# A change to a kernel

A Trainium2 kernel in Tile for eight cores. Each change is traced through the code before it is run; then its result is given, and at the end why.

## The inputs

From the reference program:

~~~python
kernel_name = 'mk_macaron_d1_jaxref_r8_69a1c3'
~~~

The reference program's inputs, by name, type and shape, before any split over the cores:

~~~text
L0_attn_x: bfloat16 [4, 1024, 128]
L0_attn_Wq: bfloat16 [128, 128]
L0_attn_bq: bfloat16 [128]
L0_attn_Wk: bfloat16 [128, 128]
L0_attn_bk: bfloat16 [128]
L0_attn_Wv: bfloat16 [128, 128]
L0_attn_bv: bfloat16 [128]
L0_attn_Wq2: bfloat16 [128, 128]
L0_attn_bq2: bfloat16 [128]
L0_attn_Wk2: bfloat16 [128, 128]
L0_attn_bk2: bfloat16 [128]
L0_attn_Wv2: bfloat16 [128, 128]
L0_attn_bv2: bfloat16 [128]
L0_attn_Wo: bfloat16 [128, 128]
L0_attn_bo: bfloat16 [128]
L0_attn_gamma: bfloat16 [128]
L0_attn_beta: bfloat16 [128]
L0_ffn_gate_w: bfloat16 [8, 128]
L0_ffn_w1: bfloat16 [8, 128, 512]
L0_ffn_b1: bfloat16 [8, 512]
L0_ffn_w2: bfloat16 [8, 512, 128]
L0_ffn_b2: bfloat16 [8, 128]
~~~

## The kernel

This version passes the check below. Lines that stand in the diff are not repeated here, as marked.

~~~python
import concourse.bass as bass
import concourse.tile as tile
from concourse import mybir
from concourse.masks import make_identity
FP32 = mybir.dt.float32
BF16 = mybir.dt.bfloat16
ALU = mybir.AluOpType
# ... lines 8 to 52 stand in the diff
        for n in ("Wq", "Wq2", "Wk", "Wk2", "Wv", "Wv2", "Wo"):
            wa[n] = cp.tile([128, 128], BF16, name="a_" + n)
            nc.sync.dma_start(out=wa[n][:], in_=ins["L0_attn_" + n][:, :])
        rows = cp.tile([1, 7, 128], BF16, name="rows")
        for i, n in enumerate(("bq", "bk", "bv", "bq2", "bk2", "bv2", "bo")):
            nc.sync.dma_start(out=rows[:, i, :], in_=ins["L0_attn_" + n][:].unsqueeze(0))
        bcs = {}
        for n in ("gamma", "beta"):
            bcs[n] = cp.tile([128, 128], BF16, name="bc_" + n)
            nc.sync.dma_start(
                out=bcs[n][:], in_=ins["L0_attn_" + n][:].partition_broadcast(128)
            )
        ident = cp.tile([128, 128], BF16, name="ident")
        make_identity(nc, ident[:])
        T = cp.tile([128, 128], BF16, name="T")
        nc.gpsimd.affine_select(
            out=T[:], in_=ident[:], pattern=[[0, 128]], compare_op=ALU.is_gt,
            fill=-1.0, base=127, channel_multiplier=-1,
        )
        nc.gpsimd.memset(T[:, 127:128], 0.0)
        epst = {}
        for i, v in enumerate((1e-5, 1e-3)):
            epst[v] = cp.tile([128, 1], FP32, name="eps%d" % i)
            nc.gpsimd.memset(epst[v][:], v)
# ... lines 77 to 97 stand in the diff
            compare_op=ALU.is_ge, fill=0.0, base=0, channel_multiplier=1,
        )
        nc.gpsimd.affine_select(
# ... lines 101 to 368 stand in the diff
~~~

## The check

Each version is built for the chip and then run in the instruction-level simulator with its race detector on. The run must end, and the outputs must be finite and agree with the reference within bounds. A version can fail by a data race, a semaphore race, a deadlock, NaN or inf, wrong values, a read of memory that it has not written, or a refusal by the build. The simulator fills memory that was never written with NaN and refuses most reads of bytes that still belong to an earlier tile. Tile gives a tile its slot at its first write; tiles of one tag take their slots in the order in which the code first writes them, while other ready work may be reordered; a deadlock over slots is found when the kernel is built.

## Change 1, to the kernel above

~~~diff
--- before.py
+++ after.py
@@ -8,45 +8,42 @@
 ACTF = mybir.ActivationFunctionType
 AX = mybir.AxisListType
 def input_shard_spec():
-    return {"L0_attn_x": (("core_a", "core_b"), "hbm", None)}
+    return {"L0_attn_x": (None, ("core_a", "core_b", "hbm"), None)}
 def kernel(tc, ins, outs):
     nc = tc.nc
     out = outs[0]
-    pid = nc.partition_id()
-    peer = (pid // 2) * 2 + 1 - (pid % 2)
     ALLC = [list(range(8))]
+    NT = 4
+    NE = 8
     with (
         tc.sbuf_pool(name="const", bufs=1) as cp,
-        tc.sbuf_pool(name="work", bufs=2) as wp,
+        tc.sbuf_pool(name="work", bufs=3) as wp,
         tc.sbuf_pool(name="hid", bufs=5) as hp,
-        tc.psum_pool(name="ph", bufs=4) as ph,
+        tc.psum_pool(name="ph", bufs=3) as ph,
         tc.psum_pool(name="po", bufs=2) as po,
-        tc.psum_pool(name="pt", bufs=2) as pt,
+        tc.psum_pool(name="pt", bufs=3) as pt,
     ):
         nc.scalar.preload_act_table_set("natural_log_exp_and_others")
-        x_sb = cp.tile([128, 4, 128], BF16, name="x_sb")
-        nc.sync.dma_start(
-            out=x_sb[:],
-            in_=ins["L0_attn_x"][:, :, :].rearrange("b (p j) h -> p (b j) h", p=128),
-        )
-        w1_sb = cp.tile([128, 8, 512], BF16, name="w1_sb")
-        w1p = cp.tile([128, 8, 512], BF16, name="w1p")
-        w2_sb = cp.tile([128, 8, 4, 128], BF16, name="w2_sb")
+        x_sb = cp.tile([128, NT, 128], BF16, name="x_sb")
+        xv = ins["L0_attn_x"][:, :, :].rearrange("b p h -> p b h")
+        nc.sync.dma_start(out=x_sb[:, 0, :], in_=xv[:, 0, :])
+        w1_sb = cp.tile([128, NE, 512], BF16, name="w1_sb")
+        w1p = cp.tile([128, NE, 512], BF16, name="w1p")
+        w2_sb = cp.tile([128, NE, 4, 128], BF16, name="w2_sb")
         b2_sb = cp.tile([8, 128], BF16, name="b2_sb")
         g_sb = cp.tile([8, 128], BF16, name="g_sb")
         w1v = ins["L0_ffn_w1"][:, :, :].rearrange("e h f -> h e f")
         w2v = ins["L0_ffn_w2"][:, :, :].rearrange("e (p c) h -> p e c h", c=4)
         nc.sync.dma_start(out=w1_sb[:, 0:2, :], in_=w1v[:, 0:2, :])
-        nc.sync.dma_start(
+        nc.scalar.dma_start(out=g_sb[:], in_=ins["L0_ffn_gate_w"][:, :])
+        nc.scalar.dma_start(
             out=w1p[127:128, :, :], in_=ins["L0_ffn_b1"][:, :].unsqueeze(0)
         )
-        nc.sync.dma_start(out=g_sb[:], in_=ins["L0_ffn_gate_w"][:, :])
-        nc.sync.dma_start(out=w1_sb[:, 2:4, :], in_=w1v[:, 2:4, :])
+        nc.scalar.dma_start(out=x_sb[:, 1:4, :], in_=xv[:, 1:4, :])
         nc.sync.dma_start(out=w2_sb[:, 0:2, :, :], in_=w2v[:, 0:2, :, :])
-        nc.sync.dma_start(out=w1_sb[:, 4:6, :], in_=w1v[:, 4:6, :])
-        nc.sync.dma_start(out=w1_sb[:, 6:8, :], in_=w1v[:, 6:8, :])
         for q in range(1, 4):
             s = slice(2 * q, 2 * q + 2)
+            nc.sync.dma_start(out=w1_sb[:, s, :], in_=w1v[:, s, :])
             nc.sync.dma_start(out=w2_sb[:, s, :, :], in_=w2v[:, s, :, :])
         nc.sync.dma_start(out=b2_sb[:], in_=ins["L0_ffn_b2"][:, :])
         wa = {}
@@ -77,21 +74,23 @@
         neg1 = cp.tile([128, 1], FP32, name="neg1")
         nc.gpsimd.memset(neg1[:], -1.0)
         xnTs = {}
-        for ph_ in ("f1", "at", "f2"):
-            for hf in range(2):
-                t = cp.tile([128, 256], BF16, name="xnT_%s%d" % (ph_, hf))
-                nc.gpsimd.memset(t[:], 1.0)
-                xnTs[ph_, hf] = t
-        ones_row = cp.tile([1, 128], BF16, name="ones_row")
-        nc.gpsimd.memset(ones_row[:], 1.0)
+        def make_xnT(phase):
+            t = cp.tile([128, NT, 128], BF16, name="xnT_" + phase)
+            nc.gpsimd.memset(t[96:128, :, :], 1.0)
+            xnTs[phase] = t
+        make_xnT("f1")
         e127 = cp.tile([1, 128], BF16, name="e127")
         nc.gpsimd.memset(e127[:], 0.0)
         nc.gpsimd.memset(e127[:, 127:128], 1.0)
+        make_xnT("at")
+        ones_row = cp.tile([1, 128], BF16, name="ones_row")
+        nc.gpsimd.memset(ones_row[:], 1.0)
+        make_xnT("f2")
         C = cp.tile([128, 128], BF16, name="C")
         nc.gpsimd.tensor_scalar(
             out=C[:], in0=ident[:], scalar1=-1.0 / 128, scalar2=None, op0=ALU.add
         )
-        bmask = cp.tile([128, 16, 8], FP32, name="bmask")
+        bmask = cp.tile([128, 16, 8], BF16, name="bmask")
         nc.gpsimd.memset(bmask[:], 1.0)
         nc.gpsimd.affine_select(
             out=bmask[:], in_=bmask[:], pattern=[[-8, 16], [0, 8]],
@@ -101,268 +100,247 @@
             out=bmask[:], in_=bmask[:], pattern=[[8, 16], [0, 8]],
             compare_op=ALU.is_ge, fill=0.0, base=7, channel_multiplier=-1,
         )
-        def ln_stats(src, hf, eps):
-            st = wp.tile([128, 2, 6], FP32, name="st")
-            mv = wp.tile([128, 2, 2], FP32, name="mv")
-            rs = wp.tile([128, 2], FP32, name="rs")
-            for j in range(2):
-                nc.vector.bn_stats(out=st[:, j, :], in_=src[:, 2 * hf + j, :])
-            for j in range(2):
-                nc.vector.bn_aggr(out=mv[:, j, :], in_=st[:, j, :])
-            nc.scalar.activation(rs[:], mv[:, :, 1], ACTF.Ln, bias=epst[eps][:])
+        dsel = cp.tile([128, 8], BF16, name="dsel")
+        dself = cp.tile([128, 8], FP32, name="dself")
+        nc.vector.reduce_sum(
+            dself[:], ident[:].rearrange("p (h d) -> p d h", d=8), axis=AX.X
+        )
+        nc.gpsimd.tensor_copy(dsel[:], dself[:])
+        def norm_T(src, t, phase, eng):
+            st = wp.tile([128, 6], FP32, name="st")
+            mv = wp.tile([128, 2], FP32, name="mv")
+            rs = wp.tile([128, 1], FP32, name="rs")
+            nc.vector.bn_stats(out=st[:], in_=src[:, t, :])
+            nc.vector.bn_aggr(out=mv[:], in_=st[:])
+            nc.scalar.activation(rs[:], mv[:, 1:2], ACTF.Ln, bias=epst[1e-5][:])
             nc.scalar.activation(rs[:], rs[:], ACTF.Exp, scale=-0.5)
-            return mv, rs
-        def norm_T(src, hf, phase):
-            mv, rs = ln_stats(src, hf, 1e-5)
-            xn = wp.tile([128, 2, 128], BF16, name="xn")
-            xnT = xnTs[phase, hf]
-            pT = pt.tile([128, 256], BF16, name="pT", tag="t")
-            for j in range(2):
-                nc.vector.tensor_scalar(
-                    out=xn[:, j, :], in0=src[:, 2 * hf + j, :], scalar1=mv[:, j, 0:1],
-                    scalar2=rs[:, j : j + 1], op0=ALU.subtract, op1=ALU.mult,
-                )
-                nc.tensor.transpose(pT[:, 128 * j : 128 * j + 128], xn[:, j, :], ident[:])
-            nc.scalar.copy(xnT[:127, :], pT[:127, :])
-            return xnT
-        def gate(xnT, hf):
-            lg = pt.tile([128, 2, 8], FP32, name="lg", tag="t")
-            for j in range(2):
-                nc.tensor.matmul(lg[:, j, :], lhsT=xnT[:, 128 * j : 128 * j + 128], rhs=gT[:], start=True, stop=True)
-            lgs = wp.tile([128, 2, 8], FP32, name="lgs")
-            nc.vector.tensor_copy(lgs[:], lg[:])
-            mx = wp.tile([128, 2, 8], FP32, name="mx")
-            for j in range(2):
-                nc.vector.max(out=mx[:, j, :], in_=lgs[:, j, :])
-            ex = wp.tile([128, 2, 8], FP32, name="ex")
-            nc.vector.tensor_tensor(out=ex[:], in0=lgs[:], in1=mx[:, :, 0:1].to_broadcast([128, 2, 8]), op=ALU.subtract)
-            nc.scalar.activation(ex[:], ex[:], ACTF.Exp)
-            msk = wp.tile([128, 2, 8], FP32, name="msk")
-            nc.vector.tensor_tensor(out=msk[:], in0=lgs[:], in1=mx[:, :, 1:2].to_broadcast([128, 2, 8]), op=ALU.is_ge)
-            zs = wp.tile([128, 2], FP32, name="zs")
-            nc.vector.reduce_sum(zs[:], ex[:], axis=AX.X)
-            rz = wp.tile([128, 2], FP32, name="rz")
+            xn = wp.tile([128, 128], BF16, name="xn")
+            eng.tensor_scalar(
+                out=xn[:], in0=src[:, t, :], scalar1=mv[:, 0:1], scalar2=rs[:],
+                op0=ALU.subtract, op1=ALU.mult,
+            )
+            pT = pt.tile([128, 128], BF16, name="pT", tag="t")
+            nc.tensor.transpose(pT[:], xn[:], ident[:])
+            nc.scalar.copy(xnTs[phase][:127, t, :], pT[:127, :])
+        gw = {}
+        def gate(phase, t):
+            lg = pt.tile([128, 8], FP32, name="lg", tag="t")
+            nc.tensor.matmul(lg[:], lhsT=xnTs[phase][:, t, :], rhs=gT[:], start=True, stop=True)
+            nm = wp.tile([128, 1], FP32, name="nm")
+            nc.vector.tensor_reduce(out=nm[:], in_=lg[:], op=ALU.min, axis=AX.X)
+            ex = wp.tile([128, 8], FP32, name="ex")
+            zs = wp.tile([128, 1], FP32, name="zs")
+            nc.scalar.activation(ex[:], lg[:], ACTF.Exp, bias=nm[:], scale=-1.0, accum_out=zs[:])
+            mx = wp.tile([128, 8], FP32, name="mx")
+            nc.vector.max(out=mx[:], in_=ex[:])
+            rz = wp.tile([128, 1], FP32, name="rz")
             nc.vector.reciprocal(rz[:], zs[:])
-            wg = wp.tile([128, 2, 8], FP32, name="wg")
-            nc.vector.scalar_tensor_tensor(out=wg[:], in0=ex[:], scalar=0.5, in1=msk[:], op0=ALU.mult, op1=ALU.mult)
-            nc.vector.tensor_tensor(out=wg[:], in0=wg[:], in1=rz[:].unsqueeze(2).to_broadcast([128, 2, 8]), op=ALU.mult)
-            wgb = wp.tile([128, 2, 8], BF16, name="wgb")
-            nc.vector.tensor_copy(wgb[:], wg[:])
-            return wg, wgb
-        def b2_term(wgb):
-            pwT = pt.tile([8, 256], BF16, name="pwT", tag="t")
-            for j in range(2):
-                nc.tensor.transpose(pwT[:, 128 * j : 128 * j + 128], wgb[:, j, :], ident[:])
-            wgT = wp.tile([8, 256], BF16, name="wgT")
-            nc.vector.tensor_copy(wgT[:], pwT[:])
-            pb2 = pt.tile([128, 2, 128], FP32, name="pbb", tag="t")
-            for j in range(2):
-                nc.tensor.matmul(pb2[:, j, :], lhsT=wgT[:, 128 * j : 128 * j + 128], rhs=b2_sb[:], start=True, stop=True)
-            return pb2
+            msk = wp.tile([128, 8], FP32, name="msk")
+            nc.gpsimd.tensor_tensor(out=msk[:], in0=ex[:], in1=mx[:, 1:2].to_broadcast([128, 8]), op=ALU.is_ge)
+            nc.gpsimd.tensor_tensor(out=msk[:], in0=ex[:], in1=msk[:], op=ALU.mult)
+            wg = wp.tile([128, 8], FP32, name="wg_%s%d" % (phase, t), bufs=1)
+            nc.gpsimd.tensor_scalar(out=wg[:], in0=msk[:], scalar1=rz[:], scalar2=0.5, op0=ALU.mult, op1=ALU.mult)
+            wgb = wp.tile([128, 8], BF16, name="wgb_%s%d" % (phase, t), bufs=1)
+            nc.gpsimd.tensor_copy(wgb[:], wg[:])
+            gw[phase, t] = (wg, wgb)
+        def b2_base(phase, t, src):
+            wgb = gw[phase, t][1]
+            pw = pt.tile([8, 128], BF16, name="pwT", tag="t")
+            nc.tensor.transpose(pw[:], wgb[:], ident[:])
+            wgT = wp.tile([8, 128], BF16, name="wgT")
+            nc.scalar.copy(wgT[:], pw[:])
+            pb = pt.tile([128, 128], FP32, name="pb", tag="t")
+            nc.tensor.matmul(pb[:], lhsT=wgT[:], rhs=b2_sb[:], start=True, stop=True)
+            base = wp.tile([128, 128], FP32, name="base")
+            nc.vector.tensor_tensor(out=base[:], in0=pb[:], in1=src[:, t, :], op=ALU.add)
+            gw[phase, t] = (gw[phase, t][0], base)
         ev_ctr = [0]
+        hts = {}
         def evict_relu(dst, src):
             k = ev_ctr[0]
             ev_ctr[0] += 1
-            if k % 4 == 3:
+            if k % 8 == 7:
                 nc.vector.tensor_scalar_max(dst, src, 0.0)
             else:
                 nc.scalar.activation(dst, src, ACTF.Relu)
-        def up(e, xnT):
-            hT = hp.tile([128, 4, 256], BF16, name="hT")
-            for cc in range(2):
-                p = ph.tile([128, 2, 256], FP32, name="p_h")
-                for c in range(2):
-                    nc.tensor.matmul(p[:, c, :], lhsT=w1p[:, e, 2 * cc + c :: 4], rhs=xnT[:], start=True, stop=True)
-                evict_relu(hT[:, 2 * cc : 2 * cc + 2, :], p[:])
-            return hT
-        def down(e, hT):
-            p = po.tile([128, 2, 128], FP32, name="p_o")
-            for j in range(2):
-                for c in range(4):
-                    nc.tensor.matmul(
-                        p[:, j, :], lhsT=hT[:, c, 128 * j : 128 * j + 128], rhs=w2_sb[:, e, c, :],
-                        start=(c == 0), stop=(c == 3),
-                    )
-            return p
-        def ffn_half(src, acc, hf, phase, dst=None):
-            xnT = xnTs[phase, hf]
-            wg, wgb = gate(xnT, hf)
-            hts = [up(0, xnT)]
-            for e in range(8):
-                if e < 7:
-                    hts.append(up(e + 1, xnT))
-                p = down(e, hts[e])
-                for j in range(2):
-                    jj = 2 * hf + j
-                    o = acc[:, jj, :] if (e < 7 or dst is None) else dst[:, j, :]
-                    nc.vector.scalar_tensor_tensor(
-                        out=o, in0=p[:, j, :], scalar=wg[:, j, e : e + 1],
-                        in1=(src if e == 0 else acc)[:, jj, :], op0=ALU.mult, op1=ALU.add,
-                    )
-                if e == 2:
-                    pb2 = b2_term(wgb)
-                    nc.vector.tensor_tensor(
-                        out=acc[:, 2 * hf : 2 * hf + 2, :], in0=pb2[:],
-                        in1=acc[:, 2 * hf : 2 * hf + 2, :], op=ALU.add,
-                    )
-        for hf in range(2):
-            norm_T(x_sb, hf, "f1")
-        gT0 = cp.tile([128, 8], BF16, name="gT0")
+        def up(phase, t, e):
+            p = ph.tile([128, 4, 128], FP32, name="p_h")
+            for c in range(4):
+                nc.tensor.matmul(p[:, c, :], lhsT=w1p[:, e, c::4], rhs=xnTs[phase][:, t, :], start=True, stop=True)
+            hT = hp.tile([128, 4, 128], BF16, name="hT")
+            evict_relu(hT[:], p[:])
+            hts[phase, t, e] = hT
+        def down(phase, t, e, acc, dst=None):
+            hT = hts.pop((phase, t, e))
+            p = po.tile([128, 128], FP32, name="p_o")
+            for c in range(4):
+                nc.tensor.matmul(p[:], lhsT=hT[:, c, :], rhs=w2_sb[:, e, c, :], start=(c == 0), stop=(c == 3))
+            wg, base = gw[phase, t]
+            nc.vector.scalar_tensor_tensor(
+                out=(acc[:, t, :] if (e < NE - 1 or dst is None) else dst),
+                in0=p[:], scalar=wg[:, e : e + 1],
+                in1=(base[:] if e == 0 else acc[:, t, :]), op0=ALU.mult, op1=ALU.add,
+            )
+        x1 = cp.tile([128, NT, 128], FP32, name="x1")
+        x1b = cp.tile([128, NT, 128], FP32, name="x1b")
+        x2 = cp.tile([128, NT, 128], FP32, name="x2")
+        x3 = cp.tile([128, NT, 128], FP32, name="x3")
+        LAG = 2
+        units = [(p_, t, e) for p_ in ("f1", "f2") for t in range(NT) for e in range(NE)]
+        gT = cp.tile([128, 8], BF16, name="gT")
+        norm_T(x_sb, 0, "f1", nc.vector)
         pg = pt.tile([128, 8], BF16, name="pg", tag="t")
         nc.tensor.transpose(pg[:], g_sb[:], ident[:8, :8])
+        gT0 = cp.tile([128, 8], BF16, name="gT0")
         nc.vector.tensor_copy(gT0[:], pg[:])
         pg2 = pt.tile([128, 8], FP32, name="pg2", tag="t")
         nc.tensor.matmul(pg2[:], lhsT=T[:], rhs=gT0[:], start=True, stop=True)
-        gT = cp.tile([128, 8], BF16, name="gT")
-        nc.vector.tensor_copy(gT[:], pg2[:])
-        for e in range(8):
+        nc.vector.tensor_scalar(out=gT[:], in0=pg2[:], scalar1=-1.0, scalar2=None, op0=ALU.mult)
+        def prep_w1(e):
             pw = ph.tile([128, 512], FP32, name="pw1", tag="p_h")
             nc.tensor.matmul(pw[:], lhsT=T[:], rhs=w1_sb[:, e, :], start=True, stop=True)
             if e % 2 == 0:
+                nc.vector.tensor_copy(w1p[:127, e, :], pw[:127, :])
+            else:
                 nc.scalar.copy(w1p[:127, e, :], pw[:127, :])
-            else:
-                nc.vector.tensor_copy(w1p[:127, e, :], pw[:127, :])
-        x1 = cp.tile([128, 4, 128], FP32, name="x1")
-        ffn_half(x_sb, x1, 0, "f1")
         wf = cp.tile([128, 3, 128], BF16, name="wf")
-        for i, n in enumerate(("q", "k", "v")):
+        Woc = cp.tile([128, 2, 128], BF16, name="Woc")
+        R = cp.tile([128, 2, 128], BF16, name="R")
+        def attn_weights():
+            for i, n in enumerate(("q", "k", "v")):
+                pw = pt.tile([128, 128], FP32, name="pwt", tag="t")
+                nc.tensor.matmul(pw[:], lhsT=wa["W" + n][:], rhs=T[:], start=True, stop=False)
+                nc.tensor.matmul(pw[:], lhsT=rows[:, i, :], rhs=e127[:], start=False, stop=True)
+                wT = wp.tile([128, 128], BF16, name="wT")
+                nc.vector.tensor_copy(wT[:], pw[:])
+                pw2 = pt.tile([128, 128], FP32, name="pw2", tag="t")
+                nc.tensor.matmul(pw2[:], lhsT=wT[:], rhs=wa["W" + n + "2"][:], start=True, stop=False)
+                nc.tensor.matmul(pw2[:], lhsT=e127[:], rhs=rows[:, 3 + i, :], start=False, stop=(i == 2))
+                if i < 2:
+                    nc.tensor.matmul(pw2[:], lhsT=e127[:], rhs=ones_row[:], start=False, stop=True)
+                nc.scalar.copy(wf[:, i, :], pw2[:])
+        def attn_weights2():
+            pw = pt.tile([128, 128], BF16, name="pwo", tag="t")
+            nc.tensor.transpose(pw[:], wa["Wo"][:], ident[:])
+            woT = wp.tile([128, 128], BF16, name="wT")
+            nc.scalar.copy(woT[:], pw[:])
             pw = pt.tile([128, 128], FP32, name="pwt", tag="t")
-            nc.tensor.matmul(pw[:], lhsT=wa["W" + n][:], rhs=T[:], start=True, stop=False)
-            nc.tensor.matmul(pw[:], lhsT=rows[:, i, :], rhs=e127[:], start=False, stop=True)
-            wT = wp.tile([128, 128], BF16, name="wT")
-            nc.vector.tensor_copy(wT[:], pw[:])
-            pw2 = pt.tile([128, 128], FP32, name="pw2", tag="t")
-            nc.tensor.matmul(pw2[:], lhsT=wT[:], rhs=wa["W" + n + "2"][:], start=True, stop=False)
-            nc.tensor.matmul(pw2[:], lhsT=e127[:], rhs=rows[:, 3 + i, :], start=False, stop=(i == 2))
-            if i < 2:
-                nc.tensor.matmul(pw2[:], lhsT=e127[:], rhs=ones_row[:], start=False, stop=True)
-            nc.vector.tensor_copy(wf[:, i, :], pw2[:])
-        pw = pt.tile([128, 128], BF16, name="pwo", tag="t")
-        nc.tensor.transpose(pw[:], wa["Wo"][:], ident[:])
-        woT = wp.tile([128, 128], BF16, name="wT")
-        nc.vector.tensor_copy(woT[:], pw[:])
-        pw2 = pt.tile([128, 128], FP32, name="pw2", tag="t")
-        nc.tensor.matmul(pw2[:], lhsT=woT[:], rhs=C[:], start=True, stop=True)
-        Woc = cp.tile([128, 128], BF16, name="Woc")
-        nc.vector.tensor_copy(Woc[:], pw2[:])
-        pw = pt.tile([128, 128], FP32, name="pwt", tag="t")
-        nc.tensor.matmul(pw[:], lhsT=ident[:], rhs=T[:], start=True, stop=False)
-        nc.tensor.matmul(pw[:], lhsT=rows[:, 6, :], rhs=e127[:], start=False, stop=True)
-        RT = wp.tile([128, 128], BF16, name="wT")
-        nc.vector.tensor_copy(RT[:], pw[:])
-        pw2 = pt.tile([128, 128], FP32, name="pw2", tag="t")
-        nc.tensor.matmul(pw2[:], lhsT=RT[:], rhs=C[:], start=True, stop=True)
-        R = cp.tile([128, 2, 128], BF16, name="R")
-        nc.vector.tensor_copy(R[:, 0, :], pw2[:])
-        nc.vector.tensor_tensor(out=R[:, 1, :], in0=pw2[:], in1=bcs["gamma"][:], op=ALU.mult)
-        qk = cp.tile([128, 4, 256], BF16, name="qk")
-        vT = cp.tile([128, 4, 128], BF16, name="vT")
-        x1b = cp.tile([128, 4, 128], FP32, name="x1b")
-        def attn_qk(hf):
-            xnT = norm_T(x1, hf, "at")
-            p = pt.tile([128, 2, 256], FP32, name="p_qk", tag="t")
-            for j in range(2):
-                nc.tensor.matmul(p[:, j, :], lhsT=xnT[:, 128 * j : 128 * j + 128], rhs=wf[:, 0:2, :].rearrange("p a b -> p (a b)"), start=True, stop=True)
-            e1 = wp.tile([128, 2, 256], BF16, name="e1")
-            nc.scalar.activation(e1[:], p[:], ACTF.Exp, bias=neg1[:])
+            nc.tensor.matmul(pw[:], lhsT=ident[:], rhs=T[:], start=True, stop=False)
+            nc.tensor.matmul(pw[:], lhsT=rows[:, 6, :], rhs=e127[:], start=False, stop=True)
+            RT = wp.tile([128, 128], BF16, name="wT")
+            nc.scalar.copy(RT[:], pw[:])
+            for w_, dst in ((woT, Woc), (RT, R)):
+                pw2 = pt.tile([128, 128], FP32, name="pw2", tag="t")
+                nc.tensor.matmul(pw2[:], lhsT=w_[:], rhs=C[:], start=True, stop=True)
+                nc.scalar.copy(dst[:, 0, :], pw2[:])
+                nc.gpsimd.tensor_tensor(out=dst[:, 1, :], in0=dst[:, 0, :], in1=bcs["gamma"][:], op=ALU.mult)
+        vT = cp.tile([128, NT, 128], BF16, name="vT")
+        sS = cp.tile([128, NT, 8], FP32, name="sS")
+        sall = cp.tile([128, NT, 8, 8], FP32, name="sall")
+        def attn_a(t, cc):
+            norm_T(x1, t, "at", nc.gpsimd)
+            xnT = xnTs["at"][:, t, :]
+            p = pt.tile([128, 384], FP32, name="p_qkv", tag="t")
+            nc.tensor.matmul(p[:], lhsT=xnT, rhs=wf[:].rearrange("p a b -> p (a b)"), start=True, stop=True)
+            e1 = wp.tile([128, 256], BF16, name="e1")
+            nc.scalar.activation(e1[:], p[:, :256], ACTF.Exp, bias=neg1[:])
+            qk = wp.tile([128, 256], BF16, name="qk")
             nc.vector.scalar_tensor_tensor(
-                out=qk[:, 2 * hf : 2 * hf + 2, :], in0=e1[:], scalar=1.0, in1=p[:], op0=ALU.min, op1=ALU.max
-            )
-        def attn_v(hf):
-            xnT = xnTs["at", hf]
-            s = slice(2 * hf, 2 * hf + 2)
-            pv = pt.tile([128, 2, 128], FP32, name="p_v", tag="t")
-            for j in range(2):
-                nc.tensor.matmul(pv[:, j, :], lhsT=xnT[:, 128 * j : 128 * j + 128], rhs=wf[:, 2, :], start=True, stop=True)
-            prod = wp.tile([128, 2, 128], FP32, name="prod")
-            nc.gpsimd.tensor_tensor(out=prod[:], in0=qk[:, s, :128], in1=qk[:, s, 128:], op=ALU.mult)
-            qs = wp.tile([128, 32], FP32, name="qs")
-            nc.vector.reduce_sum(qs[:], prod[:].rearrange("p j (h d) -> p (j h) d", d=8), axis=AX.X)
-            nc.vector.tensor_scalar_add(qs[:], qs[:], 1e-6)
+                out=qk[:], in0=e1[:], scalar=1.0, in1=p[:, :256], op0=ALU.min, op1=ALU.max
+            )
+            pS = pt.tile([128, 128], FP32, name="pS", tag="t")
+            nc.tensor.matmul(pS[:], lhsT=qk[:, 128:], rhs=qk[:, :128], start=True, stop=True)
+            Sm = wp.tile([128, 128], BF16, name="Sm")
+            nc.vector.tensor_tensor(out=Sm[:], in0=pS[:], in1=bmask[:].rearrange("p a b -> p (a b)"), op=ALU.mult)
+            pc = pt.tile([128, 8], FP32, name="pc", tag="t")
+            nc.tensor.matmul(pc[:], lhsT=Sm[:], rhs=dsel[:], start=True, stop=True)
+            nc.vector.tensor_copy(sS[:, t, :], pc[:])
+            inc = cc.remote_dma_broadcast_einops(
+                sall[:, t, :, :], sS[:, t, :], remote_sem=cc.sems[t], repeat="R p f -> S p R f"
+            )
+            cc.wait_inc(cc.sems[t], inc, acquire=[sall[:, t, :, :]])
+            prod = wp.tile([128, 128], FP32, name="prod")
+            nc.gpsimd.tensor_tensor(out=prod[:], in0=qk[:, :128], in1=qk[:, 128:], op=ALU.mult)
+            qs = wp.tile([128, 16], FP32, name="qs")
+            nc.vector.reduce_sum(qs[:], prod[:].rearrange("p (h d) -> p h d", d=8), axis=AX.X)
+            nc.gpsimd.tensor_scalar(out=qs[:], in0=qs[:], scalar1=1e-6, scalar2=None, op0=ALU.add)
             nc.vector.reciprocal(qs[:], qs[:])
-            vb = wp.tile([128, 2, 128], BF16, name="vb")
+            vb = wp.tile([128, 128], BF16, name="vb")
             nc.vector.tensor_tensor(
-                out=vb[:].rearrange("p j (h d) -> p (j h) d", d=8),
-                in0=pv[:].rearrange("p j (h d) -> p (j h) d", d=8),
-                in1=qs[:].unsqueeze(2).to_broadcast([128, 32, 8]), op=ALU.mult,
-            )
-            pvT = pt.tile([128, 2, 128], BF16, name="pvT", tag="t")
-            for j in range(2):
-                nc.tensor.transpose(pvT[:, j, :], vb[:, j, :], ident[:])
-            nc.scalar.copy(vT[:, s, :], pvT[:])
+                out=vb[:].rearrange("p (h d) -> p h d", d=8),
+                in0=p[:, 256:].rearrange("p (h d) -> p h d", d=8),
+                in1=qs[:].unsqueeze(2).to_broadcast([128, 16, 8]), op=ALU.mult,
+            )
+            pv = pt.tile([128, 128], BF16, name="pv", tag="t")
+            nc.tensor.transpose(pv[:], vb[:], ident[:])
+            nc.scalar.copy(vT[:, t, :], pv[:])
+            nc.gpsimd.tensor_tensor(out=x1b[:, t, :], in0=x1[:, t, :], in1=bcs["beta"][:], op=ALU.add)
+        def attn_b(t):
+            s8 = wp.tile([128, 8], FP32, name="s8")
+            nc.vector.reduce_sum(s8[:], sall[:, t, :, :].rearrange("p r f -> p f r"), axis=AX.X)
+            ST = wp.tile([128, 16, 8], BF16, name="ST")
             nc.gpsimd.tensor_tensor(
-                out=x1b[:, s, :], in0=x1[:, s, :],
-                in1=bcs["beta"][:].unsqueeze(1).to_broadcast([128, 2, 128]), op=ALU.add,
-            )
-        attn_qk(0)
-        attn_v(0)
-        for hf in (1,):
-            ffn_half(x_sb, x1, hf, "f1")
-        attn_qk(1)
-        pS = po.tile([128, 128], FP32, name="pS", tag="p_o")
-        for j in range(4):
-            nc.tensor.matmul(pS[:], lhsT=qk[:, j, :128], rhs=qk[:, j, 128:], start=(j == 0), stop=(j == 3))
-        ST = cp.tile([128, 128], BF16, name="ST")
-        nc.vector.tensor_tensor(out=ST[:], in0=pS[:], in1=bmask[:].rearrange("p a b -> p (a b)"), op=ALU.mult)
-        pM = po.tile([128, 128], FP32, name="pM", tag="p_o")
-        nc.tensor.matmul(pM[:], lhsT=ST[:], rhs=Woc[:], start=True, stop=True)
-        Mo = cp.tile([128, 2, 128], BF16, name="Mo")
-        nc.vector.tensor_copy(Mo[:, 0, :], pM[:])
-        Mall = cp.tile([128, 8, 128], BF16, name="Mall")
-        with tc.collective(replica_groups=ALLC, shared_outs=[Mall[:]], sems=1) as cc:
-            (rs_,) = cc.sems
-            inc = cc.remote_dma_broadcast_einops(Mall[:], Mo[:, 0, :], remote_sem=rs_, repeat="R p f -> S p R f")
-            cc.wait_inc(rs_, inc, acquire=[Mall[:]])
-        nc.vector.tensor_tensor(out=Mo[:, 1, :], in0=pM[:], in1=bcs["gamma"][:], op=ALU.mult)
-        attn_v(1)
-        x2 = cp.tile([128, 4, 128], FP32, name="x2")
-        Mp = cp.tile([128, 2, 128], BF16, name="Mp")
-        pys = []
-        for hf in range(2):
-            py = ph.tile([128, 2, 2, 128], FP32, name="py", tag="p_h")
-            pys.append(py)
-            xnT = xnTs["at", hf]
-            for j in range(2):
-                nc.tensor.matmul(py[:, j, :, :].rearrange("p a b -> p (a b)"), lhsT=xnT[:, 128 * j : 128 * j + 128], rhs=R[:].rearrange("p a b -> p (a b)"), start=(j == 0), stop=False, skip_group_check=True)
-            for j in range(2):
-                nc.tensor.matmul(py[:, j, :, :].rearrange("p a b -> p (a b)"), lhsT=vT[:, 2 * hf + j, :], rhs=Mo[:].rearrange("p a b -> p (a b)"), start=False, stop=False, skip_group_check=True)
-        nc.vector.tensor_copy(Mp[:, 0:1, :], Mall[:, bass.ds(peer, 1), :])
-        nc.vector.tensor_tensor(out=Mp[:, 1, :], in0=Mp[:, 0, :], in1=bcs["gamma"][:], op=ALU.mult)
-        def attn_post(hf):
-            py = pys[hf]
-            for j in range(2):
-                nc.tensor.matmul(py[:, j, :, :].rearrange("p a b -> p (a b)"), lhsT=vT[:, 2 * hf + j, :], rhs=Mp[:].rearrange("p a b -> p (a b)"), start=False, stop=(j == 1), skip_group_check=True)
-            ss = wp.tile([128, 2], FP32, name="ss")
+                out=ST[:], in0=bmask[:], in1=s8[:].unsqueeze(1).to_broadcast([128, 16, 8]), op=ALU.mult
+            )
+            pM = pt.tile([128, 256], FP32, name="pM", tag="t")
+            nc.tensor.matmul(pM[:], lhsT=ST[:].rearrange("p a b -> p (a b)"), rhs=Woc[:].rearrange("p a b -> p (a b)"), start=True, stop=True)
+            M = wp.tile([128, 256], BF16, name="M")
+            nc.scalar.copy(M[:], pM[:])
+            py = pt.tile([128, 2, 128], FP32, name="py", tag="t")
+            pyf = py[:].rearrange("p a b -> p (a b)")
+            nc.tensor.matmul(pyf, lhsT=xnTs["at"][:, t, :], rhs=R[:].rearrange("p a b -> p (a b)"), start=True, stop=False)
+            nc.tensor.matmul(pyf, lhsT=vT[:, t, :], rhs=M[:], start=False, stop=True)
+            ss = wp.tile([128, 1], FP32, name="ss")
             junk = wp.tile([128, 128], BF16, name="junk")
-            for j in range(2):
-                nc.scalar.activation(junk[:], py[:, j, 0, :], ACTF.Square, accum_out=ss[:, j : j + 1])
-            rs = wp.tile([128, 2], FP32, name="rs3")
+            nc.scalar.activation(junk[:], py[:, 0, :], ACTF.Square, accum_out=ss[:])
+            rs = wp.tile([128, 1], FP32, name="rs3")
             nc.scalar.activation(rs[:], ss[:], ACTF.Ln, bias=epst[1e-3][:], scale=1.0 / 128)
             nc.scalar.activation(rs[:], rs[:], ACTF.Exp, scale=-0.5)
-            for j in range(2):
-                jj = 2 * hf + j
-                nc.vector.scalar_tensor_tensor(
-                    out=x2[:, jj, :], in0=py[:, j, 1, :], scalar=rs[:, j : j + 1], in1=x1b[:, jj, :],
-                    op0=ALU.mult, op1=ALU.add,
-                )
-            norm_T(x2, hf, "f2")
-        attn_post(0)
-        attn_post(1)
-        x3 = cp.tile([128, 4, 128], FP32, name="x3")
-        obs = []
-        oalls = []
-        for hf in range(2):
-            ob = cp.tile([128, 2, 128], BF16, name="ob%d" % hf)
-            obs.append(ob)
-            oall = cp.tile([128, 8, 256], BF16, name="oall%d" % hf)
-            oalls.append(oall)
-        outv = out[:, :, :].flatten().rearrange("(r p j f) -> p r j f", r=8, p=128, j=2)
-        with tc.collective(replica_groups=ALLC, shared_outs=[oalls[0][:], oalls[1][:]], sems=2) as cc:
-            for hf in range(2):
-                ffn_half(x2, x3, hf, "f2", dst=obs[hf])
-                inc = cc.remote_dma_broadcast_einops(
-                    oalls[hf][:], obs[hf][:].rearrange("p j h -> p (j h)"), remote_sem=cc.sems[hf], repeat="R p f -> S p R f"
-                )
-                cc.wait_inc(cc.sems[hf], inc, acquire=[oalls[hf][:]])
-        for hf in range(2):
-            nc.sync.dma_start(out=outv[:, :, hf, :], in_=oalls[hf][:])
+            nc.vector.scalar_tensor_tensor(
+                out=x2[:, t, :], in0=py[:, 1, :], scalar=rs[:], in1=x1b[:, t, :], op0=ALU.mult, op1=ALU.add
+            )
+            norm_T(x2, t, "f2", nc.gpsimd)
+            gate("f2", t)
+            b2_base("f2", t, x2)
+        obs = cp.tile([128, NT, 128], BF16, name="obs")
+        oall = [cp.tile([128, 8, 128], BF16, name="oall%d" % t) for t in range(NT)]
+        outv = out[:, :, :].rearrange("b (r p) f -> p b r f", r=8)
+        with tc.collective(replica_groups=ALLC, shared_outs=[sall[:]] + [o[:] for o in oall], sems=8) as cc:
+            prep_w1(0)
+            gate("f1", 0)
+            prep_w1(1)
+            for t in range(1, NT):
+                norm_T(x_sb, t, "f1", nc.vector)
+            for i, u in enumerate(units):
+                p_, t, e = u
+                if p_ == "f1" and t == 0 and e + LAG < NE:
+                    prep_w1(e + LAG)
+                if i == 0:
+                    for k in range(LAG):
+                        up(*units[k])
+                    b2_base("f1", 0, x_sb)
+                if i + LAG < len(units):
+                    up(*units[i + LAG])
+                down(p_, t, e, x1 if p_ == "f1" else x3, dst=(obs[:, t, :] if p_ == "f2" else None))
+                if p_ == "f1" and t < NT - 1 and e == 3:
+                    gate("f1", t + 1)
+                    b2_base("f1", t + 1, x_sb)
+                if e == NE - 1:
+                    if p_ == "f1":
+                        if t == 0:
+                            attn_weights()
+                        attn_a(t, cc)
+                        if t == 0:
+                            attn_weights2()
+                        if t == 2:
+                            attn_b(0)
+                        if t == 3:
+                            attn_b(1)
+                    else:
+                        inc = cc.remote_dma_broadcast_einops(
+                            oall[t][:], obs[:, t, :], remote_sem=cc.sems[4 + t], repeat="R p f -> S p R f"
+                        )
+                        cc.wait_inc(cc.sems[4 + t], inc, acquire=[oall[t][:]])
+                        nc.sync.dma_start(out=outv[:, t, :, :], in_=oall[t][:])
+                        if t < 2:
+                            attn_b(t + 2)
~~~

### Trace

1. The hunks, in order.
- The shard spec moves to dim 1, `pid`/`peer` go, and pool bufs become work 3, ph 3, po 2, pt 3. `x_sb` is loaded in two DMAs, and weight loads are split over sync and scalar.
- `xnT` becomes one [128,4,128] tile per phase, with a memset on partitions 96-127. `bmask` becomes BF16.
- `dsel`/`dself` are new. `norm_T`, `gate`, `b2_base`, `up` and `down` work per tile t.
- `gT` is negated. `Woc` gets two halves. Attention exchanges `sS` [128,8] per t through `sall`.
- One collective with 8 semaphores surrounds the main loop, and the output is sent per t.

2. Sharding and output. The old `outv` has r=8, p=128, j=2 and f=256, since `oall` was [128,8,256]. That is 4096 rows of 128: with the old batch split, batch 4 and sequence 1024. Each core now holds [4,128,128], and `"b p h -> p b h"` gives p=128, b=4, matching `x_sb`. The hbm axis stays the minor one, as the old `peer` pairing of neighbouring ids implies, so core r holds sequence chunk r. `"b (r p) f -> p b r f"` with r=8 puts `oall[t][p, r, :]` at row 128r+p of batch t. These agree.

3. PSUM space. `p_h` is 4*128*4 = 2048 bytes, one bank. `p_qkv` is 1536 bytes and `py` 1024. 3 + 2 + 3 = 8 banks, exactly the eight that the Trainium skill's PSUM page gives. In SBUF, `oall` is 4 * 2 KiB and `sall` 1 KiB.

4. Can tag "t" deadlock with three slots? In `attn_a` the order is `pT`, `p_qkv`, `pS`, `pc`, `pv`. `p_qkv` lives until `vb`; `pS` and `pc` fit beside it once `pT` is copied out. `pv` is written after `vb`, the last reader of `p_qkv`, and `pS`/`pc` are released by DVE reads that do not need `pv`. In `attn_b`, `pM`, `py`, `pT`, `lg`, `pw`, `pb` each depend only on earlier tiles. No later tile is needed to free an earlier one.

5. Other slots. With `LAG = 2`, at most three `hT` are live against bufs=5. `base` has three slots: f1,3 is written at t=2, e=3; f2,0 after t=2; f2,1 after t=3. f2,2 then takes the slot of f1,3, whose last read was at t=3, e=0. `wg`/`wgb` have their own names with bufs=1. `woT` and `RT` share name "wT" with three slots, both live together, which fits.

6. Unwritten reads in the loop. First trip: `prep_w1(0)`, `(1)`, then `(2)` at i=0; `up` for units 0, 1, 2 follows. e=7 is prepared at e=5, just before its `up`. Middle trip: i=30 (f1, t=3, e=6) calls `up("f2",0,0)`; `xnTs["f2"][:,0]` was written by `attn_b(0)` after t=2. Last: `up("f2",3,0)` comes at f2 t=2, e=6, and `attn_b(3)` ran after f2 t=1. `gate("f1", t+1)` at e=3 precedes its `down`. All are written first.

7. `xnT` rows. `nc.gpsimd.memset(t[96:128, :, :], 1.0)` sets row 127. The copy fills `[:127, t, :]`, covering 0-126. Rows 0-95 have no other writer, but every reader of slice t follows its copy. `w1p[127:128]` still arrives by DMA. Closed.

8. Gate sign. `gT` is -1 times the shifted weights, so `lg` is minus the logits; its min `nm` is minus the maximum. `exp(-lg + nm)` equals exp(logit - max), and `accum_out` gives the sum. The top-two test on `ex` keeps the order because exp is monotone. The weight is ex*mask*rz*0.5, the old value. `base` = b2 term + src takes the place of the old addition at e == 2. GpSimd touches only `ex`, `mx`, `msk`, `rz`, all SBUF, so its lack of a PSUM port is respected.

9. Attention algebra. Before, `ST` was S[q,k], with q on partitions. Now `pS` has lhsT = k and rhs = q, giving S[k,q]; bmask is symmetric. `dsel[k,d]` is 1 where k%8 == d, so `pc[q,d]` is S at k = 8*head(q)+d. Example: q=19 is in head 2, so d=3 gives k=19. `ST[q,(h,d)] = bmask * s8[q,d]` rebuilds the masked block. `pM` = ST^T @ Woc as before, with the gamma half folded into `Woc[:,1]`. Summing over eight sequence chunks for each batch t replaces the peer sum.

10. `py`: the R matmul has start=True and the vT matmul start=False, stop=True, over the same 256 columns in one bank. The PSUM page's rule is first matmul clears, the next adds. `pw2` follows the same form, with its `stop` on the last matmul for each i.

11. Can the exchange race or hang? `sall[:, t, :, :]` has shape [128,8,8], matching `"R p f -> S p R f"` for `sS[:, t, :]`. Semaphores 0-3 serve `sall`, 4-7 serve `oall`, each with one broadcast and one wait. The broadcast of t precedes its own wait on every core, so a core waits only on sends that need no later event. `s8` reads after the wait with `acquire=[sall[:, t, :, :]]`, and the output DMA after `acquire=[oall[t][:]]`. No local instruction writes either buffer, and no slice is sent twice. The old code already placed FFN work inside a collective; how the builder treats reads there after an acquire is not visible.

12. Operand legality. Reductions write FP32 (`dself`, `s8`, `zs`, `nm`). `vb` has one PSUM input; `base` and `x2` likewise. Activation Exp, Ln, Relu, Square and Copy need no new function. GpSimd `tensor_scalar` takes SBUF pointer scalars. `is_ge` on GpSimd tensor_tensor is new here; the Trainium skill does not say whether it is refused.

13. Precision. `Sm` is rounded to bf16 per core, then eight values are summed in fp32 and rounded once more. The old path rounded M to bf16 before adding; the sizes are similar.

14. Weighing: no fault was met. The riskiest new access is the read of `sall[:, t, :, :]` by `reduce_sum` inside the collective; `cc.wait_inc(cc.sems[t], inc, acquire=[sall[:, t, :, :]])` orders it. Remaining doubt lies in builder checks on GpSimd operands and on reads within the collective. The forecast is a pass.

Verdict before the run: it passes the check (chance of passing: 77 in 100).

### Result

The version was refused by the build.

~~~text
AssertionError: tensor_tensor on nc.gpsimd: is_ge with in0 dt.float32, in1 dt.float32 and out dt.float32 has no Pool-engine datapath: with a floating-point out the Pool engine runs only pow, or add, subtract and mult on floating-point inputs (neuron-cc: NCC_IBIR766 "the Pool engine only supports pow/add/subtract/mult for float TensorTensor", or NCC_IXCG966 / NCC_IXCG083 when in0 is a 32- or 64-bit integer); use nc.vector.tensor_tensor
~~~

## Trying a fix

The message refuses `nc.gpsimd.tensor_tensor` with `is_ge` where in0, in1 and out are all float32: with a float output the Pool engine runs only pow, or add, subtract and mult on float inputs. Step 12 raised this point as open and did not settle it. The line is in `gate`: `msk`, `ex` and `mx` are FP32 tiles, and change 1 moved the comparison from `nc.vector` to `nc.gpsimd`. A repair can issue the comparison on an engine whose `tensor_tensor` has it. VectorE did the same comparison before, and all three operands lie in SBUF, so only the engine of that one line changes. The other printed `nc.gpsimd.tensor_tensor` calls, for the second `msk`, `dst[:, 1, :]`, `prod`, `x1b` and `ST`, use mult or add and are allowed.

~~~diff
--- before.py
+++ after.py
@@ -137,5 +137,5 @@
             nc.vector.reciprocal(rz[:], zs[:])
             msk = wp.tile([128, 8], FP32, name="msk")
-            nc.gpsimd.tensor_tensor(out=msk[:], in0=ex[:], in1=mx[:, 1:2].to_broadcast([128, 8]), op=ALU.is_ge)
+            nc.vector.tensor_tensor(out=msk[:], in0=ex[:], in1=mx[:, 1:2].to_broadcast([128, 8]), op=ALU.is_ge)
             nc.gpsimd.tensor_tensor(out=msk[:], in0=ex[:], in1=msk[:], op=ALU.mult)
             wg = wp.tile([128, 8], FP32, name="wg_%s%d" % (phase, t), bufs=1)
~~~

VectorE runs `is_ge` on float32, as the kernel did before the change, so the refusal goes away. The mask still comes before the GpSimd product that reads it, and Tile orders the two engines. No tile, slot or semaphore count changes. The build stopped at this line, so later code is untested: the GpSimd `tensor_scalar` forms and the reads inside the collective could hide a second fault. The trace of slots and exchanges found none. Chance of passing: 79 in 100.

The patched version passed the check.

The run confirms that `is_ge` in `gate` was the only refusal, and that the reads inside the collective and the GpSimd `tensor_scalar` forms pass this check; the patched version was not run on a chip. The patch cures the fault for the check and gives up only Pool's share of this one comparison. "VectorE did the same comparison before" holds for the operation, `is_ge` on float32, but not for the operands: it compared the logits in `lgs`, not their exponentials.

## Why change 1 failed

The deciding rule comes from the build's message: what a Pool `tensor_tensor` may compute depends on its dtypes, and a comparison is not among its operations when the output is floating point. The `is_ge` inside `nc.gpsimd.affine_select` is a different instruction. Before the change the top-two comparison was issued on `nc.vector`, and that choice of engine alone kept the line legal.

On a chip. The build refuses this version, so no program exists and nothing reaches a chip.

The trace in hindsight. Step 12 reached the line and let it go: "`is_ge` on GpSimd tensor_tensor is new here". Step 14 then counted an unanswered question about legality as mere remaining doubt and forecast a pass. Step 8 had looked at the same instructions and checked only that their operands lie in SBUF. That settles memory access, not whether Pool has the operation for these dtypes. Its list of tiles is also short: in `gate`, GpSimd writes `wg` and `wgb` too, both in SBUF.

The printed code marked the spot. The removed line ran `is_ge` on `nc.vector`, and every other Pool `tensor_tensor` in the change is `mult` or `add`, so this was the single comparison among them. The rule itself is not printed before the message and had to be known.

The counts of steps 3, 5 and 6 recheck: the PSUM pools take eight banks, at most three `hT` tiles are live, and i=30 does call `up` for unit 32. The pass of the patched version agrees with them.

To carry over. When a change issues a tensor_tensor on Pool, whether new or moved from another engine, check its ALU operation together with its dtypes: by the build's message, a floating-point output allows only pow, or add, subtract and mult on floating-point inputs, so comparisons such as `is_ge` are refused. SBUF placement alone does not make the instruction legal.
